# A change to a kernel

A Trainium2 kernel in raw Bass. Each change is traced through the code before it is run; then its result is given, and at the end why.

## The inputs

From the reference program:

~~~python
kernel_name = 'mk_adaln_d1_jaxref_r8_e7a46e'
~~~

The reference program's inputs, by name, type and shape:

~~~text
L0_attn_x: float32 [4, 512, 256]
L0_attn_wq: float32 [2048, 256]
L0_attn_wk: float32 [2048, 256]
L0_attn_wv: float32 [2048, 256]
L0_attn_wo: float32 [256, 2048]
L0_attn_q_norm_w: float32 [128]
L0_attn_k_norm_w: float32 [128]
L0_attn_rope_cos: float32 [256, 64]
L0_attn_rope_sin: float32 [256, 64]
L0_ffn_gate_weight: float32 [64, 256]
L0_ffn_Wg: float32 [64, 176, 256]
L0_ffn_Wu: float32 [64, 176, 256]
L0_ffn_Wd: float32 [64, 256, 176]
L0_ffn_Sg: float32 [352, 256]
L0_ffn_Su: float32 [352, 256]
L0_ffn_Sd: float32 [256, 352]
L0_c: float32 [4, 256]
L0_wmod: float32 [256, 1536]
~~~

## The kernel

This version passes the check below. Parts that the changes do not touch are left out, as marked.

~~~python
from contextlib import ExitStack
import concourse.bass as bass
from concourse import mybir
F32 = mybir.dt.float32
I32 = mybir.dt.int32
U32 = mybir.dt.uint32
F32R = mybir.dt.float32r
ALU = mybir.AluOpType
ACT = mybir.ActivationFunctionType
X = mybir.AxisListType.X
P = 128
B, T, D = 4, 512, 256
TT = T // P
NT = B * TT
NTOK = B * T
KC = D // P
H, DH = 16, 128
CAP = 50.0
E, M = 64, 176
MC = 88
MS = 352
K, NG, GS, TG = 6, 8, 8, 3
C = 96
MSC = [(0, 128), (128, 128), (256, 96)]
OFF = [0, 512, 1024, 896]
PW = 1536
GEARLY = 5
EARLY = 4
RING = 18
CUTS = ((38, 4), (50, 3), (64, 2))
ORING = 5
XR = 8
TR = 16
LEAD = 6
MR = 96
AHEAD = 7
SIDE = 12
STEPS = 61
TOK = D + 2 * K
RW = TOK + 1
NACC = 4
NACT = 5
SKIP = 8192.0
NOTOK = 4096
SPREAD = {10: (0, 4), 11: (4, 4), 12: (8, 4), 13: (12, 4), 14: (16, 4), 15: (20, 4)}
def build(nc, x, wqkv, wo, qkw, cossin, ct, wmod, gate, sgu, sd, wgu, wd, out):
    with ExitStack() as ctx:
        def sb(name, shape, dt=F32):
            return ctx.enter_context(nc.sbuf_tensor(name, shape, dt))
        def sem(name):
            return ctx.enter_context(nc.semaphore(name))
        ps = ctx.enter_context(nc.psum_tensor("ps", [P, 8, 512], F32))
        h2_d = nc.dram_tensor("h2_rows", (NTOK, D), F32, kind="Internal").ap()
        buf_d = nc.dram_tensor("slot_rows", (E * C, RW), F32, kind="Internal").ap()
        h2t_d = nc.dram_tensor("h2_transposed", (B, P, KC * T), F32, kind="Internal").ap()
        acc_d = [nc.dram_tensor(f"acc{a}", (NTOK, D), F32, kind="Internal").ap() for a in range(NACC)]
        mod_d = nc.dram_tensor("mod_rows", (B, 4, D), F32, kind="Internal").ap()
# ... lines 58 to 72 left out
        def part(n):
            v = arena2[:, at[0]:at[0] + n]
            at[0] += n
            return v
# ... lines 77 to 81 left out
        pay = sb("pay", [P, TT, RW])
        lrow = sb("lrow", [E, RW])
        lidx = sb("lidx", [E, 1], I32)
        sq = part(TT * 2 * DH).rearrange("p (i c d) -> p i c d", i=TT, c=2)
        qn = part(TT * DH).rearrange("p (i d) -> p i d", i=TT)
        kr = part(TT * DH).rearrange("p (i d) -> p i d", i=TT)
        on = part(TT * DH).rearrange("p (i d) -> p i d", i=TT)
# ... lines 89 to 139 left out
        warm = sb("warm", [P, 1])
        half = H * 3 * DH
        sgus = warena[:, 0:KC * 2 * MS].rearrange("p (k u m) -> p k u m", k=KC, u=2)
        shr = warena[:, 1536:1536 + TT * D].rearrange("p (i d) -> p i d", i=TT)
        acts = warena[:, 2560:2560 + NACT * T].rearrange("p (m t) -> p m t", m=NACT)
        sg = warena[:, 5120:5120 + 2 * T].rearrange("p (a t) -> p a t", a=2)
        h2t = warena[:, half:half + B * KC * T].rearrange("p (b k t) -> p b k t", b=B, k=KC)
        sds = wos[:, 8:11, :]
        w95t = warena[0:E, 2 * NT * D:2 * NT * D + NTOK]
        o95 = vx[0:E, 0:D]
        lastf = vx[0:E, D:D + 1]
        o95g = pay[:].rearrange("p i d -> p (i d)")[0:E, 0:B * D].rearrange("p (b d) -> p b d", b=B)
        xg = arena2[:, 0:XR * RW].rearrange("p (u d) -> p u d", u=XR)
        xgt = h2s.rearrange("p k t -> p (k t)")[:, 0:2 * KC * C].rearrange("p (u k c) -> p u k c", u=2, k=KC)
        gact = h2s.rearrange("p k t -> p (k t)")[0:C, 2 * KC * C:2 * KC * C + 2 * M].rearrange("p (u m) -> p u m", u=2)
        wcol = h2s.rearrange("p k t -> p (k t)")[0:C, 2 * KC * C + 2 * M:2 * KC * C + 2 * M + TR * (2 + K)].rearrange("p (u c) -> p u c", u=TR)
        tokc = h2s.rearrange("p k t -> p (k t)")[0:C, 2 * KC * C + 2 * M + TR * (2 + K):2 * KC * C + 2 * M + TR * (3 + K)].bitcast(I32)
        xnf = xn[:].rearrange("p i d -> p (i d)")
        act = xnf[0:C, 0:2 * M].rearrange("p (u m) -> p u m", u=2)
        actt = xnf[0:MC, 512:512 + 4 * C].rearrange("p (u m c) -> p u m c", u=2, m=2)
        orow = [wos[0:C, c, :] for c in (0, 1, 2, 3, 15)]
        late = XR * RW
        accs = [warena[:, NT * D:2 * NT * D].rearrange("p (i d) -> p i d", i=NT), wos[:],
                warena[:, 0:NT * D].rearrange("p (i d) -> p i d", i=NT)]
        accs.append(accs[0])
        def acc_of(e):
            return e % next(n for cut, n in CUTS if e < cut)
        def adds(a, e):
            return 16 * sum(acc_of(n) == a for n in range(e))
        tri = sb("tri", [P, P])
        trir = sb("trir", [P, P], F32R)
        onesr = sb("onesr", [P, P], F32R)
        selr = sb("selr", [P, TT, E], F32R)
        sel = selr[:].bitcast(F32)
        carr = sb("carr", [P, E], F32R)
        iota8 = sb("iota8", [P, NG])
        iotae = sb("iotae", [P, E])
        iota96 = sb("iota96", [P, E])
        iotat = sb("iotat", [P, NT], I32)
        iotat1 = sb("iotat1", [P, NT])
        heads = ctx.enter_context(ExitStack())
        def hb(name, shape):
            return heads.enter_context(nc.sbuf_tensor(name, shape, F32R))
        hth = hb("hth", [P, KC, T])
        htl = hb("htl", [P, KC, T])
        wh = hb("wh", [P, KC, 3 * DH])
        wl = hb("wl", [P, KC, 3 * DH])
        qth = hb("qth", [P, T])
        qtl = hb("qtl", [P, T])
        kth = hb("kth", [P, T])
        ktl = hb("ktl", [P, T])
        oth = hb("oth", [P, T])
        otl = hb("otl", [P, T])
        heads.close()
        wh1 = [oth, otl]
        wl1 = [kth, ktl]
        late_gu = [sb("late_h", [P, KC * T]), sb("late_l", [P, KC * T]), sb("late_wh", [P, KC * 3 * DH]), sb("late_wl", [P, KC * 3 * DH])]
        late_wd = [sb(f"late_t{i}", [P, T]) for i in range(6)]
        def gu_place(v):
            return v.rearrange("p (k m) -> p k m", k=KC)
        def wd_place(v):
            return v.rearrange("p (m d) -> p m d", m=2)
        GW, DW, tail = 2 * KC * M, 2 * D, half + 4096
        wgus = [wge[:, u] for u in range(GEARLY)]
        wgus += [gu_place(arena2[:, rat[0] + u * GW:rat[0] + (u + 1) * GW]) for u in range(2)]
        wgus += [gu_place(m[:, 0:GW]) for m in late_gu]
        wgus += [gu_place(warena[:, tail + u * GW:tail + (u + 1) * GW]) for u in range(2)]
        wgus += [gu_place(prob[:, u * GW:(u + 1) * GW]) for u in range(2)]
        wgus += [gu_place(arena2[:, late + u * GW:late + (u + 1) * GW]) for u in range(2)]
        wgus += [gu_place(rcur[:].rearrange("p c d -> p (c d)")[:, 0:GW])]
        wds = [wde[:, u] for u in range(EARLY)]
        wds += [wos[0:MR, c:c + 2, :] for c in (4, 6, 11, 13)]
        wds += [wd_place(m[0:MR, :]) for m in late_wd[0:4]]
        wds += [wd_place(vx[0:MR, (u + 1) * DW:(u + 2) * DW]) for u in range(3)]
        wds += [wd_place(m[0:MR, :]) for m in late_wd[4:6]]
        wds += [wd_place(arena2[0:MR, late + 2 * GW:late + 2 * GW + DW])]
        assert late + 2 * GW + DW <= 4096 and rat[0] + 2 * GW <= 8704 and len(wgus) == RING and len(wds) == RING
        names = """ld_x0 ld_wq0 ld_x ld_c ld_wmod ld_wmod2 ld_small ld_wqkv ld_wo ld_gate ld_sh consts fills tables
            silu_c modt_ps rows_ps modt_sb rows_sb clamp mrow_rdy mrow_out rows_in g_rdy
            wh_rdy wl_rdy h_full h_high stats aggr var_eps rstd_rdy xn_rdy hmod xt_ps ht_rdy h2t_out h2_out logit_ps
            qkv_rdy squared k_copied v_copied ss_rdy r_tmp r_rdy q_scaled qt_ps kt_ps qth_rdy kth_rdy qt_rdy kt_rdy
            s_rdy sum_inv probs pos_w capped expd p_rdy o_rdy den_rdy o_normed ot_ps oth_rdy ot_rdy woh_rdy wol_rdy y_rdy y_added h2s_rdy x2_rdy
            ones_rdy lrow_rdy rt soft rt_exp sel_rdy pos_rdy lastp_rdy lastt_ps slot_rdy tabw tab_free last_in lastp_upd carry pos_used last_gat
            last_out w95_ps w95_sb ld_sh3 ld_sd sg_ps sg_act sa_rdy sdn_ps shr_rdy
            tr1_ps xgt_rdy gu_ps gact_rdy act_rdy tr2_ps actt_rdy dn_ps orow_rdy
            wcol_rdy x_shared o95_g cmb_ps cmb cmb2 outd""".split()
        s = {n: sem(n) for n in names}
        xg_in = [sem(f"xg_in{i}") for i in range(XR)]
        w_in = [sem(f"w_in{i}") for i in range(RING)]
        ys = [sem(f"ys{a}") for a in range(NACC)]
        o95s = [sem(f"o95s{i}") for i in range(ORING)]
        acc_in = [sem(f"acc_in{b}") for b in range(B)]
        block = ctx.enter_context(nc.Block())
        sflat = ps[:, 4:7, :].rearrange("p a c -> p (a c)")
        yps = ps[:, 4:6, :].rearrange("p a (u d) -> p (a u) d", d=D)
        def cnt(b, n):
            return b * H + (n + 1)
        def head(n):
            return n % H if isinstance(n, int) else n
        def some(count):
            return not (isinstance(count, int) and count <= 0)
        def has_before(b):
            return not (isinstance(b, int) and b == 0)
        def is_last(b):
            return isinstance(b, int) and b == B - 1
        def ln1(b):
            return 0 if isinstance(b, int) and b == 0 else 2 * b - 1
        def ln2(b):
            return 2 * B - 1 if is_last(b) else 2 * b + 2
        def vslot(n):
            return n % 4
        def is_second(b, n):
            return isinstance(b, int) and isinstance(n, int) and b == 0 and n == 1
        def qbank(b, n):
            return SB if is_second(b, n) else 0
        SB = 4
        def sbank(b):
            return 6 if is_last(b) else SB
        @block.sync
        def _(sp):
            sp.dma_start(cts[:], ct).then_inc(s["ld_c"], 16)
            xr, nf = x.rearrange("(i p) d -> p i d", p=P), 3
            sp.dma_start(xs[:, 0:TT, :], xr[:, 0:TT, :]).then_inc(s["ld_x0"], 16)
            sp.dma_start(wmods[:, :, 0:2 * D], wmod[:, :, 0:2 * D]).then_inc(s["ld_wmod"], 16)
            sp.dma_start(wq[:, :, 0:nf, :], wqkv[:, :, 0:nf, :]).then_inc(s["ld_wq0"], 16)
            sp.dma_start(wmods[:, :, 2 * D:6 * D], wmod[:, :, 2 * D:6 * D]).then_inc(s["ld_wmod2"], 16)
            sp.dma_start(qkws[:], qkw).then_inc(s["ld_small"], 16)
            sp.dma_start(css[:], cossin).then_inc(s["ld_small"], 16)
            sp.dma_start(wq[:, :, nf:H, :], wqkv[:, :, nf:H, :]).then_inc(s["ld_wqkv"], 16)
            sp.dma_start(xs[:, TT:NT, :], xr[:, TT:NT, :]).then_inc(s["ld_x"], 16)
            sp.dma_start(wos[:], wo).then_inc(s["ld_wo"], 16)
            sp.dma_start(gates[:], gate).then_inc(s["ld_gate"], 16)
            def gate_ups(us):
                for u in us:
                    sp.dma_start(wgus[u], wgu[u]).then_inc(w_in[u], 16)
            def downs(us):
                for u in us:
                    sp.dma_start(wds[u], wd[u]).then_inc(w_in[u], 16)
            gate_ups(range(GEARLY))
            downs(range(EARLY))
            sp.wait_ge(s["fills"], 2)
            sp.dma_start(buf_d.rearrange("(a p) c -> p a c", p=P),
                         pay[:, 0, :].unsqueeze(1).to_broadcast([P, E * C // P, RW])).then_inc(s["tables"], 16)
            for a in range(NACC):
                sp.dma_start(acc_d[a].rearrange("(i p) d -> p i d", p=P),
                             pay[:, 0, 0:D].unsqueeze(1).to_broadcast([P, NT, D])).then_inc(s["tables"], 16)
            sp.wait_ge(s["mrow_rdy"], 1)
            sp.dma_start(mod_d, mrow).then_inc(s["mrow_out"], 16)
            sp.wait_ge(s["mrow_out"], 16)
            def rows_of(b):
                sp.dma_start(rcur[:].rearrange("p c d -> p (c d)"),
                             mod_d[b, 0:3, :].rearrange("c d -> (c d)").unsqueeze(0).to_broadcast([P, 3 * D])).then_inc(s["rows_in"], 16)
            rows_of(0)
            sp.dma_start(rgb[:], mod_d[:, 3, :].unsqueeze(0).to_broadcast([P, B, D])).then_inc(s["rows_in"], 16)
            h2_rows = h2_d.rearrange("(b i p) d -> p b i d", b=B, p=P)
            gate_ups(range(5, 7))
            sp.sem_inc(s["tab_free"], 1)
            def batch_out(b):
                sp.wait_ge(s["hmod"], 2 * b + 2)
                sp.dma_start(h2_rows[:, bass.ds(b, 1)].squeeze(1), pay[:, :, 0:D]).then_inc(s["h2_out"], 16)
                rows_of(b + 1)
                sp.wait_ge(s["h2s_rdy"], b + 1)
                sp.dma_start(h2t_d[bass.ds(b, 1)].squeeze(0), h2s.rearrange("p k t -> p (k t)")).then_inc(s["h2t_out"], 16)
            for b in range(B - 2):
                batch_out(b)
                sp.wait_ge(s["tabw"], 16 * TT * K * (b + 1))
                sp.sem_inc(s["tab_free"], 1)
            batch_out(B - 2)
            sp.wait_ge(s["wl_rdy"], cnt(B - 1, 7))
            sp.wait_ge(s["h2t_out"], 16 * (B - 1))
            sp.dma_start(sgus, sgu).then_inc(s["ld_sh"], 16)
            sp.dma_start(h2t[:, 0:B - 1].rearrange("p b k t -> p b (k t)"), h2t_d[0:B - 1].rearrange("b p n -> p b n")).then_inc(s["ld_sh"], 16)
            sp.wait_ge(s["y_rdy"], 2 * cnt(B - 1, 11))
            sp.dma_start(sds[:, 0:2, :], sd[0:2 * P, :].rearrange("(m p) d -> p m d", p=P)).then_inc(s["ld_sd"], 16)
            sp.dma_start(sds[0:MS - 2 * P, 2, :], sd[2 * P:MS, :]).then_inc(s["ld_sd"], 16)
            sp.wait_ge(s["qkv_rdy"], B * H)
            gate_ups(range(7, 13))
            sp.wait_ge(s["wol_rdy"], cnt(B - 1, H - 2))
            downs(range(4, 8))
            sp.wait_ge(s["s_rdy"], 3 * B * H)
            downs(range(8, 12))
            sp.wait_ge(s["o_rdy"], B * H)
            gate_ups(range(13, 15))
            downs(range(12, 15))
            sp.wait_ge(s["tabw"], 16 * TT * K * (B - 1))
            sp.sem_inc(s["tab_free"], 1)
            sp.wait_ge(s["y_rdy"], 2 * B * H)
            downs(range(15, 17))
            sp.wait_ge(s["x2_rdy"], 2 * B + 1)
            gate_ups(range(15, 17))
            downs(range(17, 18))
            sp.wait_ge(s["hmod"], 2 * B)
            sp.dma_start(h2_rows[:, B - 1], pay[:, :, 0:D]).then_inc(s["h2_out"], 16)
            sp.wait_ge(s["h2s_rdy"], B)
            sp.dma_start(h2t_d[B - 1], h2s.rearrange("p k t -> p (k t)")).then_inc(s["h2t_out"], 16)
            sp.wait_ge(s["h2t_out"], 16 * B)
            sp.dma_start(h2t[:, B - 1].rearrange("p k t -> p (k t)"), h2t_d[B - 1]).then_inc(s["ld_sh3"], 16)
            gate_ups(range(17, 18))
            sp.wait_ge(s["last_gat"], 16)
            sp.wait_ge(s["tables"], 16 * (1 + NACC))
            for e in range(XR):
                sp.dma_start(xg[C - 1:C, e, :], lrow[e:e + 1, :]).then_inc(xg_in[e], 16)
            sp.wait_ge(s["tabw"], 16 * NT * K)
            for e in range(XR):
                sp.dma_start(xg[0:C - 1, e, :], buf_d[e * C:(e + 1) * C - 1, :]).then_inc(xg_in[e], 16)
                if e == 0:
                    sp.dma_start(buf_d.rearrange("(e s) c -> e s c", e=E)[XR:E, C - 1, :], lrow[XR:E, :]).then_inc(s["last_out"], 16)
            def gate_up(e):
                sp.wait_ge(s["gu_ps"], e + 1)
                sp.dma_start(wgus[e % RING], wgu[e + RING]).then_inc(w_in[e % RING], 16)
            def more_sum(a):
                sp.wait_ge(ys[a], adds(a, E))
                for b in range(B):
                    sp.dma_start(accs[a][:, b * TT:(b + 1) * TT], acc_d[a][b * T:(b + 1) * T].rearrange("(i p) d -> p i d", p=P)).then_inc(acc_in[b], 16)
            for e in range(E + 2):
                if e + RING < E:
                    gate_up(e)
                if e == 42:
                    more_sum(3)
                if e == 53:
                    sp.wait_ge(s["cmb2"], B)
                    more_sum(2)
            sp.wait_ge(s["cmb2"], 2 * B)
            for a in range(2):
                sp.wait_ge(ys[a], adds(a, E))
            for u in range(ORING):
                sp.wait_ge(o95s[u], 16 * len(range(u, E, ORING)))
            for b in range(B):
                for a in range(2):
                    sp.dma_start(accs[a][:, b * TT:(b + 1) * TT], acc_d[a][b * T:(b + 1) * T].rearrange("(i p) d -> p i d", p=P)).then_inc(acc_in[b], 16)
            for b in range(B):
                sp.wait_ge(s["cmb"], b + 1)
                sp.dma_start(out[b * T:(b + 1) * T].rearrange("(i p) d -> p i d", p=P), xs[:, b * TT:(b + 1) * TT, :]).then_inc(s["outd"], 16)
            sp.wait_ge(s["outd"], 16 * B)
            sp.wait_ge(s["h2_out"], 16 * B)
        @block.gpsimd
        def _(pool):
            pool.memset(ident[:], 0.0).then_inc(s["consts"], 1)
            pool.memset(tri[:], 1.0).then_inc(s["consts"], 1)
            pool.memset(neghalf[:], -0.5).then_inc(s["consts"], 1)
            pool.wait_ge(s["consts"], 3)
            pool.affine_select(out=ident[:], in_=ident[:], compare_op=ALU.not_equal, fill=1.0, base=0,
                               pattern=[[-1, P]], channel_multiplier=1).then_inc(s["consts"], 1)
            pool.affine_select(out=tri[:], in_=tri[:], compare_op=ALU.is_gt, fill=0.0, base=0,
                               pattern=[[1, P]], channel_multiplier=-1).then_inc(s["consts"], 1)
            pool.memset(vx[:], 1.0).then_inc(s["ones_rdy"], 1)
            pool.memset(pay[:, :, 0:TOK], 0.0).then_inc(s["fills"], 1)
            pool.memset(pay[:, :, TOK:RW].bitcast(I32), NOTOK).then_inc(s["fills"], 1)
            pool.memset(lrow[:, D:D + 1], 1.0).then_inc(s["lrow_rdy"], 1)
            pool.memset(lrow[:, D + 1:D + K], 0.0).then_inc(s["lrow_rdy"], 1)
            pool.iota(lrow[:, D + K:TOK], pattern=[[0, K]], base=0, channel_multiplier=1, allow_small_or_imprecise_dtypes=True).then_inc(s["lrow_rdy"], 1)
            pool.memset(lrow[:, TOK:RW].bitcast(I32), NOTOK).then_inc(s["lrow_rdy"], 1)
            pool.iota(iota8[:], pattern=[[1, NG]], base=0, channel_multiplier=0, allow_small_or_imprecise_dtypes=True).then_inc(s["consts"], 1)
            pool.iota(iotae[:], pattern=[[1, E]], base=0, channel_multiplier=0, allow_small_or_imprecise_dtypes=True).then_inc(s["consts"], 1)
            pool.iota(iota96[:], pattern=[[C, E]], base=0, channel_multiplier=0, allow_small_or_imprecise_dtypes=True).then_inc(s["consts"], 1)
            pool.iota(iotat[:], pattern=[[P, NT]], base=0, channel_multiplier=1, allow_small_or_imprecise_dtypes=True).then_inc(s["consts"], 1)
            pool.iota(iotat1[:], pattern=[[P, NT]], base=1, channel_multiplier=1, allow_small_or_imprecise_dtypes=True).then_inc(s["consts"], 1)
            def ln_rstd(l):
                pool.wait_ge(s["aggr"], TT * (l + 1))
                pool.tensor_scalar(rstd[:], mv[:, :, 1], 1e-5, None, ALU.add).then_inc(s["var_eps"], 1)
                pool.wait_ge(s["var_eps"], l + 1)
                pool.tensor_tensor(rstd[:], rstd[:], neghalf[:, 0:TT], ALU.pow).then_inc(s["rstd_rdy"], 1)
            def norms(b, n):
                pool.wait_ge(s["ss_rdy"], cnt(b, n))
                pool.tensor_scalar(rtmp[:], ss[:], 1.0 / DH, 1e-6, ALU.mult, ALU.add).then_inc(s["r_tmp"], 1)
                pool.wait_ge(s["r_tmp"], cnt(b, n))
                pool.tensor_tensor(rn[:, bass.ds(head(n), 1), :].squeeze(1), rtmp[:], neghalf[:], ALU.pow).then_inc(s["r_rdy"], 1)
            def mask(b, n):
                pool.wait_ge(s["expd"], cnt(b, n))
                d = prob[:].rearrange("p (a c) -> p a c", a=3)[:, :, 0:P]
                pool.affine_select(out=d, in_=d, compare_op=ALU.is_ge, fill=0.0, base=0,
                                   pattern=[[0, 3], [1, P]], channel_multiplier=-1).then_inc(s["p_rdy"], 1)
                d = prob[:, OFF[3]:OFF[3] + P]
                pool.affine_select(out=d, in_=d, compare_op=ALU.is_ge, fill=0.0, base=0,
                                   pattern=[[1, P]], channel_multiplier=-1).then_inc(s["p_rdy"], 1)
            def table(ks):
                for i, k in ks:
                    pool.indirect_dma_start(buf_d, bass.IndirectOffsetOnAxis(ap=sloti[:, i * K + k:i * K + k + 1], axis=0),
                                            pay[:, i, :], None, bounds_check=E * C - 1, oob_is_err=False).then_inc(s["tabw"], 16)
            ik = [(i, k) for i in range(TT) for k in range(K)]
            def period(b, p):
                static = isinstance(p, int)
                if static and p == 3 and has_before(b):
                    ln_rstd(ln2(b - 1))
                if static and p == (5 if has_before(b) else 1) and not is_last(b):
                    ln_rstd(ln1(b + 1))
                mask(b, p)
                first, many = SPREAD[p] if static and p in SPREAD and has_before(b) else (0, 0)
                if many:
                    pool.wait_ge(s["slot_rdy"], TT * (b - 1) + (first + many - 1) // K + 1)
                    table(ik[first:first + 1])
                if not (is_last(b) and static and p >= H - 2):
                    norms(b, p + 2)
                if many:
                    table(ik[first + 1:first + many])
            ln_rstd(0)
            norms(0, 0)
            norms(0, 1)
            for p in range(2):
                period(0, p)
            for p in range(2, SIDE):
                period(0, p)
            pool.wait_ge(s["tables"], 16 * (1 + NACC))
            for b in range(B - 1):
                for p in range(SIDE, H):
                    period(b, p)
                for p in range(SIDE):
                    period(b + 1, p)
            for p in range(SIDE, H):
                period(B - 1, p)
            ln_rstd(ln2(B - 1))
            for i in range(TT // 2):
                pool.wait_ge(s["slot_rdy"], TT * (B - 1) + i + 1)
                table(ik[i * K:(i + 1) * K])
            pool.wait_ge(s["lastp_rdy"], 1)
            pool.wait_ge(s["h2_out"], 16 * B)
            pool.wait_ge(s["lrow_rdy"], 4)
            pool.indirect_dma_start(lrow[:, 0:D], None, h2_d, bass.IndirectOffsetOnAxis(ap=lidx[:, 0:1], axis=0),
                                    bounds_check=NTOK - 1, oob_is_err=False).then_inc(s["last_gat"], 16)
            for i in range(TT // 2, TT):
                pool.wait_ge(s["slot_rdy"], TT * (B - 1) + i + 1)
                table(ik[i * K:(i + 1) * K])
            for e in range(E):
                pool.wait_ge(s["wcol_rdy"], 2 * e + 2)
                pool.wait_ge(s["orow_rdy"], e + 1)
                if e >= NACC:
                    pool.wait_ge(ys[acc_of(e)], adds(acc_of(e), e))
                pool.indirect_dma_start(acc_d[acc_of(e)], bass.IndirectOffsetOnAxis(ap=tokc[:, e % TR:e % TR + 1], axis=0),
                                        orow[e % ORING], None, bounds_check=NTOK - 1, oob_is_err=False,
                                        compute_op=ALU.add).then_inc(ys[acc_of(e)], 16)
        @block.scalar
        def _(a):
            act_ = nc.scalar.activation
            a.wait_ge(s["ld_c"], 16)
            act_(sc[:], cts[:], ACT.Silu).then_inc(s["silu_c"], 1)
            a.wait_ge(s["silu_c"], 1)
            a.wait_ge(s["modt_ps"], 1)
            act_(modt[:].rearrange("p j b -> p (j b)"), ps[:, 2, 0:4 * B], ACT.Tanh).then_inc(s["modt_sb"], 1)
            a.wait_ge(s["modt_sb"], 1)
            act_(modt[:].rearrange("p j b -> p (j b)"), ps[:, 2, 0:4 * B], ACT.Copy).then_inc(s["modt_sb"], 1)
            def take(b, n):
                a.wait_ge(s["qkv_rdy"], cnt(b, n))
                if some(cnt(b, n - 1)):
                    a.wait_ge(s["ss_rdy"], cnt(b, n - 1))
                q0 = qbank(b, n)
                act_(sq, ps[:, q0:q0 + TT, 0:2 * DH].rearrange("p i (c d) -> p i c d", c=2), ACT.Square).then_inc(s["squared"], 1)
                if is_second(b, n):
                    qk_high(0, 0)
                act_(kr, ps[:, q0:q0 + TT, DH:2 * DH], ACT.Copy).then_inc(s["k_copied"], 1)
                dst = vx[:, bass.ds(vslot(n) * TT * (DH + 1), TT * (DH + 1))].rearrange("p (i d) -> p i d", i=TT)[:, :, 0:DH]
                a.wait_ge(s["ones_rdy"], 1)
                act_(dst, ps[:, q0:q0 + TT, 2 * DH:3 * DH], ACT.Copy).then_inc(s["v_copied"], 1)
            def h_high(b):
                if has_before(b):
                    a.wait_ge(s["qkv_rdy"], cnt(b - 1, H - 1))
                for k in range(KC):
                    a.wait_ge(s["h_full"], KC * b + k + 1)
                    act_(hth[:, k, :], xn[:].rearrange("p i d -> p (i d)").rearrange("p (k t) -> p k t", k=KC)[:, k, :], ACT.Copy).then_inc(s["h_high"], 1)
            def weights_high(b, n):
                if isinstance(b, int) and isinstance(n, int) and (b, n) == (0, 2):
                    a.wait_ge(s["qkv_rdy"], cnt(0, 0))
                elif some(cnt(b, n - 1)):
                    a.wait_ge(s["qkv_rdy"], cnt(b, n - 1))
                act_(wh[:], wq[:, :, bass.ds(head(n), 1), :].squeeze(2), ACT.Copy).then_inc(s["wh_rdy"], 1)
            def second_high():
                for k in range(KC):
                    ins = act_(wh1[k][:, 0:3 * DH], wq[:, k, 1, :], ACT.Copy)
                ins.then_inc(s["wh_rdy"], 1)
            def cap(b, n):
                for q, (j, w) in ((1, (0, 512)), (2, (1, 384)), (2, (3, 128)), (3, (2, 256))):
                    a.wait_ge(s["s_rdy"], 3 * cnt(b, n) + (q - 3))
                    act_(prob[:, OFF[j]:OFF[j] + w], sflat[:, OFF[j]:OFF[j] + w], ACT.Tanh,
                         scale=rn[:, bass.ds(head(n), 1), TT + j:TT + j + 1].squeeze(1)).then_inc(s["capped"], 1)
            def exps(b, n):
                a.wait_ge(s["capped"], 4 * cnt(b, n))
                act_(prob[:, 0:1280], prob[:, 0:1280], ACT.Exp, scale=CAP).then_inc(s["expd"], 1)
            def out_t(b, n):
                a.wait_ge(s["ot_ps"], cnt(b, n))
                act_(oth[:], ps[:, 7, :], ACT.Copy).then_inc(s["oth_rdy"], 1)
            def wo_high(b, n):
                if some(cnt(b, n - 1)):
                    a.wait_ge(s["y_rdy"], 2 * cnt(b, n - 1))
                act_(woh[:], wos[:, bass.ds(head(n), 1), :].squeeze(1), ACT.Copy).then_inc(s["woh_rdy"], 1)
            def qk_high(b, n):
                if some(cnt(b, n - 1)):
                    a.wait_ge(s["s_rdy"], 3 * cnt(b, n - 1))
                a.wait_ge(s["qt_ps"], cnt(b, n))
                act_(qth[:], ps[:, 2, :], ACT.Copy).then_inc(s["qth_rdy"], 1)
                a.wait_ge(s["kt_ps"], cnt(b, n))
                act_(kth[:], ps[:, 3, :], ACT.Copy, scale=g[:, bass.ds(head(n), 1)]).then_inc(s["kth_rdy"], 1)
            def h2_static(b):
                a.wait_ge(s["xt_ps"], ln2(b) + 1)
                act_(h2s, ps[:, sbank(b):sbank(b) + KC, :], ACT.Copy).then_inc(s["h2s_rdy"], 1)
            def route_exp(b):
                a.wait_ge(s["soft"], b + 1)
                for i in range(TT):
                    ins = act_(lg[:, i, :], ps[:, sbank(b), i * E:(i + 1) * E], ACT.Exp, bias=mx[:, i:i + 1], accum_out=rs[:, i:i + 1])
                ins.then_inc(s["rt_exp"], 1)
            def period(b, p):
                static = isinstance(p, int)
                cap(b, p)
                if some(cnt(b, p - 1)):
                    out_t(b, p - 1)
                if not (is_last(b) and static and p == H - 1):
                    qk_high(b, p + 1)
                if some(cnt(b, p - 1)):
                    wo_high(b, p - 1)
                exps(b, p)
                if isinstance(p, int) and p == 4 and has_before(b):
                    h2_static(b - 1)
                if isinstance(p, int) and p == 5 and has_before(b):
                    route_exp(b - 1)
                if not (is_last(b) and isinstance(p, int) and p >= H - 2):
                    take(b, p + 2)
                    if static and p == H - 3 and not is_last(b):
                        h_high(b + 1)
                    if not (is_last(b) and static and p == H - 3):
                        weights_high(b, p + 3)
                if static and p == 8 and has_before(b):
                    a.wait_ge(s["h2t_out"], 16 * b)
            a.wait_ge(s["ld_wq0"], 16)
            weights_high(0, 0)
            second_high()
            h_high(0)
            take(0, 0)
            weights_high(0, 2)
            a.wait_ge(s["g_rdy"], 4)
            take(0, 1)
            a.wait_ge(s["ld_wqkv"], 16)
            for p in range(2):
                period(0, p)
            with a.Fori(2, SIDE) as p:
                period(0, p)
            for b in range(B - 1):
                for p in range(SIDE, H):
                    period(b, p)
                for p in range(SIDE):
                    period(b + 1, p)
            for p in range(SIDE, H):
                period(B - 1, p)
            def shared_silu(j):
                mw = MSC[j % 3][1]
                a.wait_ge(s["sg_ps"], j + 1)
                if j >= 2:
                    a.wait_ge(s["sa_rdy"], j - 1)
                act_(sg[0:mw, j % 2, :], ps[0:mw, 2 * (j % 2), :], ACT.Silu).then_inc(s["sg_act"], 1)
            wo_high(B - 1, H - 1)
            shared_silu(0)
            shared_silu(1)
            out_t(B - 1, H - 1)
            shared_silu(2)
            shared_silu(3)
            act_(warm[:], neghalf[:, 0:1], ACT.Exp)
            h2_static(B - 1)
            route_exp(B - 1)
            for j in range(4, 3 * B):
                shared_silu(j)
            def e_xgt(e, base):
                a.wait_ge(s["tr1_ps"], base + e + 1)
                act_(xgt[:, e % 2], ps[:, 0, 0:KC * C].rearrange("p (k c) -> p k c", k=KC), ACT.Copy).then_inc(s["xgt_rdy"], 1)
            def e_silu(e, base):
                a.wait_ge(s["gu_ps"], base + e + 1)
                act_(gact[:, e % 2], ps[0:C, 1 + e % 2, 0:M], ACT.Silu).then_inc(s["gact_rdy"], 1)
            def e_orow(e, base):
                a.wait_ge(s["dn_ps"], base + e + 1)
                if e >= ORING:
                    a.wait_ge(ys[acc_of(e - ORING)], adds(acc_of(e - ORING), e - ORING + 1))
                    a.wait_ge(o95s[e % ORING], 16 * (e // ORING))
                a.wait_ge(s["wcol_rdy"], 2 * e + 2)
                act_(orow[e % ORING], ps[0:C, 4 + e % 2, 0:D], ACT.Copy,
                     scale=wcol[:, e % TR, 0:1]).then_inc(s["orow_rdy"], 1)
            def e_last_row(e):
                a.wait_ge(s["orow_rdy"], e + 1)
                a.dma_start(o95[e:e + 1, :], orow[e % ORING][C - 1:C, :]).then_inc(o95s[e % ORING], 16)
            def e_down(e):
                a.wait_ge(s["dn_ps"], e + 1)
                a.dma_start(wds[e % RING], wd[e + RING]).then_inc(w_in[e % RING], 16)
            def e_rows(n):
                if n == XR:
                    a.wait_ge(s["last_out"], 16)
                a.wait_ge(s["wcol_rdy"], 2 * (n - XR) + 2)
                a.dma_start(xg[0:C, n % XR, :], buf_d[n * C:(n + 1) * C, :]).then_inc(xg_in[n % XR], 16)
            def e_period(e, base):
                if e == 0 and isinstance(base, int):
                    e_xgt(0, 0)
                if not (isinstance(base, int) and base + e + 1 >= E):
                    e_xgt(e + 1, base)
                e_silu(e, base)
                if e >= 3:
                    e_last_row(e - 3)
                if not (isinstance(base, int) and base + e < 2):
                    e_orow(e - 2, base) if e >= 2 or isinstance(base, int) else e_orow(e - 2 + XR, base - XR)
                if XR <= e + LEAD < E:
                    e_rows(e + LEAD)
                if e >= 2 and e - 2 + RING < E:
                    e_down(e - 2)
            for e in range(E):
                e_period(e, 0)
            e_last_row(E - 3)
            e_orow(E - 2, 0)
            e_last_row(E - 2)
            e_orow(E - 1, 0)
            e_last_row(E - 1)
            for q in range(4):
                a.wait_ge(s["w95_ps"], q + 1)
                act_(w95t[:, q * T:(q + 1) * T], ps[0:E, (6 + q) % 8, :], ACT.Copy).then_inc(s["w95_sb"], 1)
        @block.vector
        def _(v):
            tt, ts, cp = nc.vector.tensor_tensor, nc.vector.tensor_scalar, nc.vector.tensor_copy
            def ln_stats(l, b):
                for i in range(TT):
                    nc.vector.bn_stats(bst[:, i, :], xs[:, bass.ds(b * TT + i, 1), :].squeeze(1)).then_inc(s["stats"], 1)
                v.wait_ge(s["stats"], TT * (l + 1))
                for i in range(TT):
                    nc.vector.bn_aggr(mv[:, i, :], bst[:, i, :]).then_inc(s["aggr"], 1)
            def ln_norm(l, b):
                v.wait_ge(s["aggr"], TT * (l + 1))
                v.wait_ge(s["rstd_rdy"], l + 1)
                for i in range(TT):
                    ts(xn[:, i, :], xs[:, bass.ds(b * TT + i, 1), :].squeeze(1), mv[:, i, 0:1], rstd[:, i:i + 1],
                       ALU.subtract, ALU.mult).then_inc(s["xn_rdy"], 1)
            def h_modulated(b):
                v.wait_ge(s["xt_ps"], ln1(b) + 1)
                for k in range(KC):
                    ts(full[:, k, :], ps[:, (SB if has_before(b) else 0) + k, :], modt[:, 2 + k, bass.ds(b, 1)], modt[:, k, bass.ds(b, 1)], ALU.mult, ALU.add).then_inc(s["h_full"], 1)
            full = xn[:].rearrange("p i d -> p (i d)").rearrange("p (k t) -> p k t", k=KC)
            def h_low(b):
                for k in range(KC):
                    v.wait_ge(s["h_high"], KC * b + k + 1)
                    tt(htl[:, k, :], full[:, k, :], hth[:, k, :].bitcast(F32), ALU.subtract).then_inc(s["ht_rdy"], 1)
            def weights_low(b, n):
                v.wait_ge(s["wh_rdy"], cnt(b, n))
                tt(wl[:], wq[:, :, bass.ds(head(n), 1), :].squeeze(2), wh[:].bitcast(F32), ALU.subtract).then_inc(s["wl_rdy"], 1)
            def second_low():
                v.wait_ge(s["wh_rdy"], 2)
                for k in range(KC):
                    ins = tt(wl1[k][:, 0:3 * DH], wq[:, k, 1, :], wh1[k][:, 0:3 * DH].bitcast(F32), ALU.subtract)
                ins.then_inc(s["wl_rdy"], 1)
# ... lines 678 to 685 left out
            def h2_scaled(b):
                v.wait_ge(s["aggr"], TT * (ln2(b) + 1))
                for i in range(TT):
                    nc.vector.scalar_tensor_tensor(out=xn[:, i, :], in0=xs[:, bass.ds(b * TT + i, 1), :].squeeze(1), scalar=mv[:, i, 0:1],
                                                   in1=rcur[:, 2, :], op0=ALU.subtract, op1=ALU.mult).then_inc(s["xn_rdy"], 1)
# ... lines 691 to 700 left out
            def rows_out():
                v.wait_ge(s["rows_ps"], 1)
                cp(mrow, ps[0:B, 6:8, :].rearrange("p a (u d) -> p (a u) d", d=D)).then_inc(s["rows_sb"], 1)
            def squares_sum(b, n):
                v.wait_ge(s["squared"], cnt(b, n))
                if some(cnt(b, n - 1)):
                    v.wait_ge(s["r_rdy"], cnt(b, n - 1))
                nc.vector.tensor_reduce(ss[:].rearrange("p (c i) -> p i c", c=2), sq, X, ALU.add).then_inc(s["ss_rdy"], 1)
            def q_scale(b, n):
                v.wait_ge(s["r_rdy"], cnt(b, n))
                v.wait_ge(s["v_copied"], cnt(b, n))
                q0 = qbank(b, n)
                tt(qn, ps[:, q0:q0 + TT, 0:DH], rn[:, bass.ds(head(n), 1), 0:TT].squeeze(1).unsqueeze(2).to_broadcast([P, TT, DH]), ALU.mult).then_inc(s["q_scaled"], 1)
            def qk_t(b, n):
                v.wait_ge(s["qth_rdy"], cnt(b, n))
                tt(qtl[:], ps[:, 2, :], qth[:].bitcast(F32), ALU.subtract).then_inc(s["qt_rdy"], 1)
                v.wait_ge(s["kth_rdy"], cnt(b, n))
                nc.vector.scalar_tensor_tensor(out=ktl[:], in0=ps[:, 3, :], scalar=g[:, bass.ds(head(n), 1)], in1=kth[:].bitcast(F32),
                                               op0=ALU.mult, op1=ALU.subtract).then_inc(s["kt_rdy"], 1)
            def out_low(b, n):
                v.wait_ge(s["oth_rdy"], cnt(b, n))
                tt(otl[:], ps[:, 7, :], oth[:].bitcast(F32), ALU.subtract).then_inc(s["ot_rdy"], 1)
            def wo_low(b, n):
                v.wait_ge(s["woh_rdy"], cnt(b, n))
                tt(wol[:], wos[:, bass.ds(head(n), 1), :].squeeze(1), woh[:].bitcast(F32), ALU.subtract).then_inc(s["wol_rdy"], 1)
# ... lines 726 to 742 left out
            def shared_mul(j):
                mw = MSC[j % 3][1]
                v.wait_ge(s["sg_act"], j + 1)
                if j >= NACT:
                    v.wait_ge(s["sdn_ps"], 2 * ((j - NACT) // 3 + 1))
                tt(acts[0:mw, j % NACT, :], ps[0:mw, 2 * (j % 2) + 1, :], sg[0:mw, j % 2, :], ALU.mult).then_inc(s["sa_rdy"], 1)
            rt = [0]
            def step(b, ins, wait=True):
                rt[0] += 1
                ins.then_inc(s["rt"], 1)
                if wait:
                    v.wait_ge(s["rt"], STEPS * b + rt[0])
            def e3(ap, n):
                return ap.unsqueeze(2).to_broadcast([P, TT, n])
            def max8(b, v8, src, keep):
                for i in range(TT):
                    step(b, nc.vector.max(v8[:, i, :], src[:, i, :]), i == TT - 1)
                step(b, nc.vector.memset(v8[:, :, keep:8], -1.0))
            def taken(b, c, out, v8, src):
                for i in range(TT):
                    step(b, nc.vector.match_replace(out[:, i, :], v8[:, i, :], src[:, i, :], -1.0), i == TT - 1)
            def route_soft(b):
                rt[0] = 0
                v.wait_ge(s["logit_ps"], b + 1)
                nc.vector.tensor_reduce(mx, ps[:, sbank(b), 0:TT * E].rearrange("p (i e) -> p i e", i=TT), X, ALU.max, negate=True).then_inc(s["soft"], 1)
# ... lines 768 to 776 left out
            def route_experts(b):
                max8(b, w8, tmp, K)
                taken(b, 5, left, w8, tmp)
                ts(selr[:], left, 0.0, None, ALU.is_lt).then_inc(s["sel_rdy"], 1)
            def route_counts(b):
                for i in range(TT):
                    step(b, nc.vector.max_index(ei[:, i, :], w8[:, i, :], tmp[:, i, :]), i == TT - 1)
                step(b, cp(pay[:, :, D + K:TOK], ei[:, :, 0:K]))
                step(b, tt(pay[:, :, D:D + K], w8[:, :, 0:K], e3(rs, K), ALU.mult), False)
                step(b, cp(pay[:, :, TOK].bitcast(I32), iotat[:, bass.ds(b * TT, TT)]), False)
# ... lines 787 to 795 left out
            def route_tile(b, i):
                for k in range(K):
                    ins = nc.vector.scalar_tensor_tensor(out=hit[:, k, :], in0=iotae[:], scalar=pay[:, i, D + K + k:D + K + k + 1], in1=slotm[:, i, :],
                                                         op0=ALU.is_equal, op1=ALU.mult, accum_out=slotf[:, i * K + k:i * K + k + 1])
                    step(b, ins, k == K - 1)
                cp(sloti[:, i * K:(i + 1) * K], slotf[:, i * K:(i + 1) * K]).then_inc(s["slot_rdy"], 1)
            def route_over(b):
                step(b, nc.vector.scalar_tensor_tensor(out=over, in0=over, scalar=1.0 / SKIP, in1=sel, op0=ALU.mult, op1=ALU.mult))
                step(b, tt(over, over, lg, ALU.mult))
                step(b, tt(w95[:, bass.ds(b * TT, TT), :], over, e3(rs, E), ALU.mult))
            def route_last(b):
                step(b, tt(tmp, sel, e3(iotat1[:, bass.ds(b * TT, TT)], E), ALU.mult))
                step(b, nc.vector.tensor_reduce(rmax, tmp.rearrange("p i e -> p e i"), X, ALU.max))
                tt(lastp, lastp, rmax, ALU.max).then_inc(s["lastp_upd"], 1)
                v.wait_ge(s["lastp_upd"], b + 1)
            def route_carry(b):
                step(b, nc.vector.tensor_reduce(count, sel.rearrange("p i e -> p e i"), X, ALU.add))
                step(b, tt(carr[:], carr[:].bitcast(F32), count, ALU.add))
            route = {5: route_soft, 6: route_groups, 7: route_experts, 8: route_counts, 9: route_slots}
            def rows_signed():
                v.wait_ge(s["rows_sb"], 1)
                ts(mrow[:, 2, :], mrow[:, 2, :], 1.0, None, ALU.add).then_inc(s["clamp"], 1)
                ts(sign, mrow[:, 0:4:3, :], 0.0, 2.0, ALU.is_ge, ALU.mult).then_inc(s["clamp"], 1)
                nc.vector.scalar_tensor_tensor(out=mrow[:, 0:4:3, :], in0=mrow[:, 0:4:3, :], scalar=-1.0, in1=mrow[:, 0:4:3, :],
                                               op0=ALU.mult, op1=ALU.max).then_inc(s["clamp"], 1)
            def rows_clamped():
                v.wait_ge(s["clamp"], 3)
                ts(mrow[:, 0:4:3, :], mrow[:, 0:4:3, :], 0.25, None, ALU.max).then_inc(s["clamp"], 1)
                v.wait_ge(s["clamp"], 4)
                nc.vector.scalar_tensor_tensor(out=mrow[:, 0:4:3, :], in0=sign, scalar=-1.0, in1=mrow[:, 0:4:3, :],
                                               op0=ALU.add, op1=ALU.mult).then_inc(s["mrow_rdy"], 1)
            def period(b, p):
                if some(cnt(b, p - 1)):
                    out_low(b, p - 1)
                if not (is_last(b) and isinstance(p, int) and p == H - 1):
                    qk_t(b, p + 1)
                if some(cnt(b, p - 1)):
                    wo_low(b, p - 1)
                if isinstance(p, int) and has_before(b):
                    if p == 1:
                        x_attended(b - 1)
                    if p == 2:
                        ln_stats(ln2(b - 1), b - 1)
                    if p == 3:
                        h2_scaled(b - 1)
                        h2_modulated(b - 1)
                    if p == 5:
                        v.wait_ge(s["h2_out"], 16 * b)
                        v.wait_ge(s["h2s_rdy"], b)
                    if p in route:
                        route[p](b - 1)
                    if 9 <= p < 9 + TT:
                        route_tile(b - 1, p - 9)
                    if p == 10:
                        route_over(b - 1)
                    if p == 11:
                        route_carry(b - 1)
                    if p == 14:
                        route_last(b - 1)
                        assert rt[0] == STEPS, rt[0]
                if isinstance(p, int) and not is_last(b):
                    if p == (4 if has_before(b) else 0):
                        ln_stats(ln1(b + 1), b + 1)
                    if p == (5 if has_before(b) else 1):
                        ln_norm(ln1(b + 1), b + 1)
                    if p == H - 3:
                        h_modulated(b + 1)
                if not (is_last(b) and isinstance(p, int) and p >= H - 2):
                    squares_sum(b, p + 2)
                if some(cnt(b, p - 1)):
                    y_add(b, p - 1)
                o_norm(b, p)
                if is_last(b) and isinstance(p, int) and p == H - 1:
                    shared_mul(0)
                if not (is_last(b) and isinstance(p, int) and p >= H - 2):
                    q_scale(b, p + 2)
                    if isinstance(p, int) and p == H - 3 and not is_last(b):
                        h_low(b + 1)
                    if not (is_last(b) and isinstance(p, int) and p == H - 3):
                        weights_low(b, p + 3)
# ... lines 876 to 920 left out
            def x_most(b):
                v.wait_ge(s["y_added"], 2 * cnt(b, H - 2))
                xb = xs[:, b * TT:(b + 1) * TT, :]
                v.wait_ge(s["rows_in"], 16 * (b + 2))
                tt(yacc, yacc, rcur[:, 0:1, :].to_broadcast([P, TT, D]), ALU.mult).then_inc(s["x2_rdy"], 1)
                v.wait_ge(s["x2_rdy"], 2 * b + 1)
                tt(xb, xb, yacc, ALU.add).then_inc(s["x2_rdy"], 1)
# ... lines 928 to 935 left out
            def shared_half(b, q):
                v.wait_ge(s["sdn_ps"], 2 * b + (q + 1))
                if b > 0:
                    v.wait_ge(s["x_shared"], b)
                tt(shr[:, 2 * q:2 * q + 2, :], ps[:, 4 + q, :].rearrange("p (i d) -> p i d", i=2),
                   rgb[:, b:b + 1, :].to_broadcast([P, 2, D]), ALU.mult).then_inc(s["shr_rdy"], 1)
            def shared_res(b):
                v.wait_ge(s["shr_rdy"], 2 * b + 2)
                xb = xs[:, b * TT:(b + 1) * TT, :]
                tt(xb, xb, shr, ALU.add).then_inc(s["x_shared"], 1)
            def shared_add(b):
                shared_half(b, 0)
                shared_half(b, 1)
                shared_res(b)
# ... lines 950 to 991 left out
            def e_weight(e):
                v.wait_ge(xg_in[e % XR], 16 * (e // XR + 2))
                cp(tokc[:, e % TR:e % TR + 1], xg[0:C, e % XR, TOK:TOK + 1].bitcast(I32)).then_inc(s["wcol_rdy"], 1)
                nc.vector.scalar_tensor_tensor(out=wcol[:, e % TR, 2:2 + K], in0=xg[0:C, e % XR, D + K:TOK], scalar=float(e),
                                               in1=xg[0:C, e % XR, D:D + K], op0=ALU.is_equal, op1=ALU.mult,
                                               accum_out=wcol[:, e % TR, 0:1]).then_inc(s["wcol_rdy"], 1)
            def e_mul(e, base):
                v.wait_ge(s["gact_rdy"], base + e + 1)
                v.wait_ge(s["gu_ps"], base + e + 1)
                tt(act[:, e % 2], ps[0:C, 1 + e % 2, M:2 * M], gact[:, e % 2], ALU.mult).then_inc(s["act_rdy"], 1)
            def e_act_t(e, base):
                v.wait_ge(s["tr2_ps"], base + e + 1)
                cp(actt[:, e % 2], ps[0:MC, 3, 0:2 * C].rearrange("p (m c) -> p m c", m=2)).then_inc(s["actt_rdy"], 1)
            def e_period(e, base):
                e_mul(e, base)
                if not (isinstance(base, int) and base + e < 1):
                    e_act_t(e - 1, base)
            def more_scaled(a, b):
                sl = slice(b * TT, (b + 1) * TT)
                v.wait_ge(acc_in[b], 16 * (4 - a))
                tt(accs[a][:, sl], accs[a][:, sl], rgb[:, b:b + 1, :].to_broadcast([P, TT, D]), ALU.mult).then_inc(s["cmb2"], 1)
            def more_added(a, b):
                sl = slice(b * TT, (b + 1) * TT)
                if b == 0:
                    v.wait_ge(s["x_shared"], B * (4 - a))
                v.wait_ge(s["cmb2"], B * (3 - a) + b + 1)
                tt(xs[:, sl], xs[:, sl], accs[a][:, sl], ALU.add).then_inc(s["x_shared"], 1)
            def last_added(b):
                sl = slice(b * TT, (b + 1) * TT)
                v.wait_ge(s["cmb_ps"], b + 1)
                v.wait_ge(s["x_shared"], 2 * B + b + 1)
                tt(xs[:, sl], xs[:, sl], ps[:, 2 * b:2 * b + 2, :].rearrange("p a (u d) -> p (a u) d", d=D), ALU.add).then_inc(s["x_shared"], 1)
# ... lines 1024 to 1054 left out
        def _(pe):
# ... lines 1056 to 1062 left out
            def mod_rows():
                pe.wait_ge(s["ld_wmod2"], 16)
                for h in range(2):
                    for k in range(KC):
                        last = mm(ps[0:B, 6 + h, :], sc[:, k, :], wmods[:, k, 2 * D + h * T:2 * D + (h + 1) * T],
                                  start=(k == 0), stop=(k == KC - 1))
                last.then_inc(s["rows_ps"], 1)
            def xn_t(src, bank):
                for k in range(KC):
                    for i in range(TT):
                        last = pe.transpose(ps[:, bank + k, i * P:(i + 1) * P], src[:, i, k * P:(k + 1) * P], ident[:])
                last.then_inc(s["xt_ps"], 1)
# ... lines 1075 to 1132 left out
            def o_t(b, n):
                pe.wait_ge(s["o_normed"], 2 * cnt(b, n))
                for i in range(TT):
                    last = pe.transpose(ps[:, 7, i * P:(i + 1) * P], on[:, i, :], ident[:])
                last.then_inc(s["ot_ps"], 1)
# ... lines 1138 to 1157 left out
            def h1_t(b):
                pe.wait_ge(s["xn_rdy"], TT * (ln1(b) + 1))
                xn_t(xn, SB if has_before(b) else 0)
            def h2_t(b):
                pe.wait_ge(s["hmod"], 2 * b + 2)
                xn_t(pay, sbank(b))
            def router(b):
                pe.wait_ge(s["h2s_rdy"], b + 1)
                for i in range(TT):
                    for k in range(KC):
                        last = mm(ps[:, sbank(b), i * E:(i + 1) * E], h2s[:, k, i * P:(i + 1) * P], gates[:, k, :], start=(k == 0), stop=(k == KC - 1))
                last.then_inc(s["logit_ps"], 1)
# ... lines 1170 to 1186 left out
            def period(b, p):
                static = isinstance(p, int)
                scores(b, p)
                if some(cnt(b, p - 1)):
                    o_t(b, p - 1)
                if not (is_last(b) and static and p == H - 1):
                    qk_t(b, p + 1)
                if static and p in (4, 5, 9) and has_before(b) or static and p == H - 3 and not is_last(b):
                    pe.wait_ge(s["capped"], 4 * cnt(b, p))
                    if p == 4:
                        h2_t(b - 1)
                    elif p == 5:
                        router(b - 1)
                    elif p == 9:
                        positions(b - 1)
                    else:
                        h1_t(b + 1)
                if is_last(b) and static and p >= H - 2:
                    if p == H - 2:
                        pe.wait_ge(s["ld_sh"], 32)
                    shared_up(p - (H - 2))
                if not (is_last(b) and static and p >= H - 2):
                    qkv(b, p + 2, (2, TT) if static and b == 0 and p == 0 else (0, TT))
                if static and p == 4 and has_before(b):
                    pe.wait_ge(s["h2s_rdy"], b)
                if static and p == 5 and has_before(b):
                    pe.wait_ge(s["rt_exp"], b)
                if static and p == 9 and has_before(b):
                    pe.wait_ge(s["pos_used"], b)
                if static and p == H - 3 and not is_last(b):
                    pe.wait_ge(s["h_full"], KC * (b + 2))
                if some(cnt(b, p - 1)):
                    pe.wait_ge(s["capped"], 4 * cnt(b, p))
                    proj(b, p - 1)
                pv(b, p)
# ... lines 1222 to 1279 left out
            def tr1(e):
                pe.wait_ge(xg_in[e % XR], 16 * (e // XR + 2))
                pe.wait_ge(s["xgt_rdy"], e)
                for k in range(KC):
                    last = pe.transpose(ps[:, 0, k * C:(k + 1) * C], xg[0:C, e % XR, k * P:(k + 1) * P], ident[0:C, 0:C])
                last.then_inc(s["tr1_ps"], 1)
            def gu(e):
                pe.wait_ge(s["xgt_rdy"], e + 1)
                pe.wait_ge(w_in[e % RING], 32 * (e // RING + 1))
                for k in range(KC):
                    last = mm(ps[0:C, 1 + e % 2, 0:2 * M], xgt[:, e % 2, k, :], wgus[e % RING][:, k, :], start=(k == 0), stop=(k == KC - 1))
                last.then_inc(s["gu_ps"], 1)
            def tr2(e):
                pe.wait_ge(s["act_rdy"], e + 1)
                pe.wait_ge(s["actt_rdy"], e)
                for m in range(2):
                    last = pe.transpose(ps[0:MC, 3, m * C:(m + 1) * C], act[:, e % 2, m * MC:(m + 1) * MC], ident[0:C, 0:C])
                last.then_inc(s["tr2_ps"], 1)
# ... lines 1298 to 1328 left out
def kernel(**inputs):
# ... lines 1330 to 1332 left out
    def a(name):
        return np.asarray(inputs[name])
    def headw(name):
        return a(name).reshape(H, DH, D).transpose(2, 0, 1)
# ... lines 1337 to 1356 left out
    for name, v in arrays.items():
        feed[f"in_{name}"] = c(v)
        args.append(nc.dram_tensor(f"in_{name}", v.shape, F32, kind="ExternalInput").ap())
    args.append(nc.dram_tensor("out_0", (NTOK, D), F32, kind="ExternalOutput").ap())
# ... lines 1361 to 1364 left out
~~~

## The check

Each version is built for the chip and then run in the instruction-level simulator with its race detector on. The run must end, and the outputs must be finite and agree with the reference within bounds. A version can fail by a data race, a semaphore race, a deadlock, NaN or inf, wrong values, a read of memory that it has not written, or a refusal by the build. The simulator fills memory that was never written with NaN and refuses most reads of bytes that still belong to an earlier tile. The race detector takes semaphore waits and drains, with what follows from them, as order. Queue order serves between TensorE's matmuls and transposes, except in the row-tile case below; on another engine it does not order a compute instruction's write after an earlier compute instruction's read, whatever the distance. It also counts as data races, when nothing orders them, two engines on one PSUM bank and 32-partition quadrant, reads included; two matmuls from different row tiles of one tiling mode into one bank and quadrant; and two Pool instructions in which different Q7 cores both read or both write the same 16 partitions, the cores being counted from each operand's start partition. A wait on an engine's compute instruction covers its earlier compute instructions. Most reads of SBUF or PSUM bytes last written under another tensor's name are refused, padding included.

## Change 1, to the kernel above

~~~diff
--- before.py
+++ after.py
@@ -448,17 +448,20 @@
             for p in range(SIDE, H):
                 period(B - 1, p)
             ln_rstd(ln2(B - 1))
+            def table_paced(i):
+                pool.wait_ge(s["slot_rdy"], TT * (B - 1) + i + 1)
+                for k in range(K):
+                    pool.wait_ge(s["tabw"], 16 * (K * (TT * (B - 1) + i) + k - 2))
+                    table(ik[i * K + k:i * K + k + 1])
             for i in range(TT // 2):
-                pool.wait_ge(s["slot_rdy"], TT * (B - 1) + i + 1)
-                table(ik[i * K:(i + 1) * K])
+                table_paced(i)
             pool.wait_ge(s["lastp_rdy"], 1)
             pool.wait_ge(s["h2_out"], 16 * B)
             pool.wait_ge(s["lrow_rdy"], 4)
             pool.indirect_dma_start(lrow[:, 0:D], None, h2_d, bass.IndirectOffsetOnAxis(ap=lidx[:, 0:1], axis=0),
                                     bounds_check=NTOK - 1, oob_is_err=False).then_inc(s["last_gat"], 16)
             for i in range(TT // 2, TT):
-                pool.wait_ge(s["slot_rdy"], TT * (B - 1) + i + 1)
-                table(ik[i * K:(i + 1) * K])
+                table_paced(i)
             for e in range(E):
                 pool.wait_ge(s["wcol_rdy"], 2 * e + 2)
                 pool.wait_ge(s["orow_rdy"], e + 1)
~~~

### Trace

1. The diff by hunk.
 - Added `table_paced(i)`: one `slot_rdy` wait, then for each k in 0..5 a wait on `tabw` and one `table(...)` call with a single pair. It touches `tabw`, `slot_rdy`, `sloti`, `pay` and `buf_d`.
 - First loop (i = 0, 1): the wait and the six-scatter call become `table_paced(i)`.
 - Second loop (i = 2, 3), after the `lrow` gather: the same replacement.

2. Are the same scatters issued? `ik` lists (i, k) with k fastest, so `ik[i * K + k:i * K + k + 1]` is exactly (i, k). For i = 0 it gives entries 0..5, for i = 1 entries 6..11, and for i = 3 entries 18..23. That is 24 scatters, as before, each with `.then_inc(s["tabw"], 16)`. The final `sp.wait_ge(s["tabw"], 16 * NT * K)` asks for 16*16*6 = 1536. Earlier batches give 72 scatters (`SPREAD` covers 24 entries for each of three batches) and this one gives 24, so the total is 96*16 = 1536. The total holds.

3. Is the operand order kept? `slot_rdy` is waited at 12+i+1, that is 13 at i = 0 and 16 at i = 3, before any scatter of that tile. `cp(sloti[...])` increments `slot_rdy` after writing the indices. The loop introduces no new operand or buffer, so this part adds no memory hazard.

4. Can the new waits hang? The wait before scatter n (counted from 0, n = 72 + 6i + k) is 16*(n - 2). At that point n scatters have been issued on Pool, so 16*n will arrive without further issue. First trip: n = 72, value 1120. Middle trip: i = 1, k = 5, n = 83, value 1296. Last trip: n = 95, value 1488. Every value is below what the already issued scatters deliver, so no cycle arises. The `lrow` gather between the two halves increments `last_gat` and does not change the arithmetic.

5. Which increments can meet each wait? For n = 72, 73 and 74 the values are 1120, 1136 and 1152. SP waits `tabw` at `16 * TT * K * (B - 1)` = 1152 and then raises `tab_free`; the consumer of `tab_free` is in left-out lines, so whether the old 72 had all landed here is not printed. The later trips do not depend on it.

6. Trip i = 0, k = 3: n = 75, and the wait is 16*73 = 1168. Scatters 72, 73 and 74 have been issued, and nothing has waited for any of them: the preceding wait value was 1152, which the first 72 scatters alone supply. The three scatters can supply up to 48 increments above 1152, and the wait needs 16 of them. Must those 16 be scatter 72's? The Trainium skill's page on DMA says each of 16 engines posts its own +1 as its share lands. It says two DMAs in flight on one semaphore can fill each other's count, so an intermediate value does not show that the earlier one has landed. All three are `pool.indirect_dma_start` onto the one semaphore, and that page states that the engines finish independently. Scatter 73's and 74's increments can therefore meet the wait in place of scatter 72's. The suspicion stands.

7. The same form recurs. At i = 1, k = 0 (n = 78, value 1216) scatters up to 77 are issued and several may be open. At i = 3, k = 5 (n = 95, value 1488) scatters 93 and 94 are open at least. No wait in between asks for the full issued count, so nothing closes the ambiguity. The gather's waits are on `lastp_rdy`, `h2_out` and `lrow_rdy`, none of which concerns `tabw`.

8. How do other DMA waits compare on the printed lines? `ys[acc_of(e)]` is waited at `adds(acc_of(e), e)`, every scatter issued to that accumulator, before the next goes out. `xg_in` and `w_in` have one semaphore per slot. SP's `tabw` waits ask for whole batches. The new waits ask for a value short of what is in flight.

9. Does the ambiguity spoil data? The waits only pace issue. No access to `buf_d`, `pay` or `sloti` relies on them, and the readers still wait for 1536. Values would be unchanged and no data race is added.

10. Weighing: counts, operands and progress hold. The single fault is the partial wait on a semaphore shared by in-flight DMAs, first at value 1168, and it is present on every schedule because Pool issues the three scatters before that wait with no full wait between. The forecast is that the detector reports a semaphore race on `tabw`. The remaining doubt is whether its model treats scatters of one Pool queue as completing in order.

Verdict before the run: it fails with a semaphore race (chance of passing: 8 in 100).

### Result

The version failed with a semaphore race.

~~~text
SemaphoreRace: Pool (I-1052) waits for semaphore $182 tabw >= 1168, which can be met by Pool (I-1041) (incremented it to 1168) and also by Pool (I-1049) (incremented it to 1200): on hardware the wait may pass after either.
~~~

## Trying a fix

Step 6 found this fault: I-1052 is the 1168 wait before scatter 75, I-1041 is scatter 72 and I-1049 scatter 74, reaching 1200. Each wait must count every issued scatter; doing so at k = 0 and 3 keeps the bound of three in flight.

~~~diff
--- before.py
+++ after.py
@@ -452,5 +452,6 @@
                 pool.wait_ge(s["slot_rdy"], TT * (B - 1) + i + 1)
                 for k in range(K):
-                    pool.wait_ge(s["tabw"], 16 * (K * (TT * (B - 1) + i) + k - 2))
+                    if k % 3 == 0:
+                        pool.wait_ge(s["tabw"], 16 * (K * (TT * (B - 1) + i) + k))
                     table(ik[i * K + k:i * K + k + 1])
             for i in range(TT // 2):
~~~

The waits become 1152, 1200, 1248 and so on to 1488, each equal to 16 times the scatters already issued, so no open scatter can stand in for another, and later increments follow the wait. All counted increments arrive without further issue, so no hang arises, and the total stays 1536 for SP. The window now refills in groups of three. The remaining risk is a fault at another wait that this message hid, which seems small. Chance of passing: 94 in 100.

The patched version passed the check.

The patched version passed, which confirms that waits on every issued scatter remove the report; it was not run on a chip. The patch cures the fault and keeps at most three scatters in flight. It gives up the sliding window: scatter 75 now also waits for 73 and 74. The try's "Each wait must count every issued scatter" holds for one shared semaphore where nothing else orders the increments; a semaphore per in-flight slot would also serve.

## Why change 1 failed

A count reached on a semaphore names no particular DMA: if an increment that a wait did not count may be in flight together with one that it counts, and is ordered neither after the wait nor after the increments it counted, it can stand in for one of them. The message reports a case of this at 1168, and the DMA page of the Trainium skill supports it: each engine posts its own +1.

Before the change this part of Pool had no `tabw` wait. SP's last one, `sp.wait_ge(s["tabw"], 16 * NT * K)`, needs all 1536.

On a chip, a wait that passes early would only issue a scatter sooner, as the passing kernel does. No printed access relies on these waits, so by the code only the checker objects (not run on a chip).

The trace in hindsight. The forecast before the run was right, and step 6 decided it. The numbers recount correctly: 1120, 1136 and 1152 for the first three waits, 1216 at n = 78, 1488 at n = 95, 1536 in all. The result settles the doubt of step 10 for this wait: the detector does not take the increments of these scatters on `tabw` as landing in order. Step 5 stopped at left-out lines on whether the first 72 had landed. The message names 1168 rather than an earlier wait, which makes it likely that they were ordered, but the printed lines do not show it. The pass of the patched version agrees with step 9 that the data is unharmed, though the failing version's own outputs were not shown.

To carry over. When a change throttles DMAs that share one semaphore, compare each wait value with the full count of those already issued. If it is lower, and a DMA that it does not count may be in flight together with one that it counts, the uncounted DMA's increments can meet it.
